# A change to a kernel

A Trainium2 kernel in raw Bass. Each change is traced through the code before it is run; then its result is given, and at the end why.

## The inputs

From the reference program:

~~~python
kernel_name = 'mk_conv_preact_d2_conv_nchw256_r2_5adcac'
_drawn_inputs = setup_inputs
def setup_inputs(seed: int=0):
    np.random.seed(seed)
    _w = jnp.asarray
    def _rec_inputs():
        import jax
        import jax.numpy as jnp
        _gk = jax.random.key(seed)
        x = -0.0003929 + 0.9999 * jax.random.normal(jax.random.fold_in(_gk, 1), (16, 128, 32, 32), jnp.float32)
        return x
    x = _rec_inputs()
    def _L0_conv_setup():
        import jax, jax.numpy as jnp
        import numpy as np
        from jax import lax
        BN_EPS = 1e-05
        key = jax.random.key(seed)
        ks = jax.random.split(key, 4)
        B, C1, H, W = (16, 128, 32, 32)
        E, C2, K = (4, 128, 3)
        x = jax.random.normal(ks[0], (B, C1, H, W), dtype=jnp.float32)
        w_route = jax.random.normal(ks[1], (E, C1), dtype=jnp.float32) * 0.02
        b_route = jnp.zeros((E,), dtype=jnp.float32)
        w_experts = jax.random.normal(ks[2], (E, C2, C1, K, K), dtype=jnp.float32) * 0.02
        bn_gamma = jnp.ones((C2,), dtype=jnp.float32)
        bn_beta = jnp.zeros((C2,), dtype=jnp.float32)
        bn_mean = jnp.zeros((C2,), dtype=jnp.float32)
        bn_var = jnp.ones((C2,), dtype=jnp.float32)
        return {'x': x, 'w_route': w_route, 'b_route': b_route, 'w_experts': w_experts, 'bn_gamma': bn_gamma, 'bn_beta': bn_beta, 'bn_mean': bn_mean, 'bn_var': bn_var}
    _L0_conv_all = _L0_conv_setup()
    _L0_conv_in = {k: v for k, v in _L0_conv_all.items() if k in ('w_route', 'b_route', 'w_experts', 'bn_gamma', 'bn_beta', 'bn_mean', 'bn_var')}
    del _L0_conv_all
    def _L1_conv_setup():
        import jax, jax.numpy as jnp
        import numpy as np
        key = jax.random.key(seed)
        kx, kw = jax.random.split(key)
        x = jax.random.normal(kx, (32, 128, 56, 56), dtype=jnp.float32)
        W = jax.random.normal(kw, (128, 128, 3, 3), dtype=jnp.float32)
        return {'x': x, 'W': W}
    _L1_conv_all = _L1_conv_setup()
    _L1_conv_in = {k: v for k, v in _L1_conv_all.items() if k in ('W',)}
    del _L1_conv_all
    return {'x': x, 'L0_conv_w_route': _L0_conv_in['w_route'], 'L0_conv_b_route': _L0_conv_in['b_route'], 'L0_conv_w_experts': _L0_conv_in['w_experts'], 'L0_conv_bn_gamma': _L0_conv_in['bn_gamma'], 'L0_conv_bn_beta': _L0_conv_in['bn_beta'], 'L0_conv_bn_mean': _L0_conv_in['bn_mean'], 'L0_conv_bn_var': _L0_conv_in['bn_var'], 'L1_conv_W': _L1_conv_in['W']}
def setup_inputs(seed=0):
    import zlib
    import numpy as np
    out = dict(_drawn_inputs(seed))
    spreads = {'L0_conv_b_route': (0.0, 0.381),
     'L0_conv_bn_gamma': (1.0, 0.2),
     'L0_conv_bn_beta': (0.0, 0.1),
     'L0_conv_bn_mean': (0.0, 0.1),
     'L0_conv_bn_var': (1.0, 0.2)}
    factors = {'L0_conv_w_route': 52.774}
    for name, (base, spread) in spreads.items():
        noise = np.random.default_rng([zlib.crc32(name.encode()), seed]).standard_normal(out[name].shape)
        drawn = base * np.exp(spread * noise) if base else spread * noise
        out[name] = jnp.asarray(drawn.astype(out[name].dtype))
    for name, factor in factors.items():
        out[name] = (out[name] * factor).astype(out[name].dtype)
    return out
~~~

## The kernel

This version passes the check below. Parts that the changes do not touch are left out, as marked.

~~~python
from contextlib import ExitStack
import numpy as np
import concourse.bass as bass
from concourse import mybir
F32 = mybir.dt.float32
F16 = mybir.dt.float16
I32 = mybir.dt.int32
ALU = mybir.AluOpType
ACT = mybir.ActivationFunctionType
B, C, H, W = 16, 128, 32, 32
E, K = 4, 3
HW = H * W
GSIZE = 4
PH = H + 2
KCO = K * C
BANK = 512
GN_EPS = 1e-5
BN_EPS = 1e-5
ACT_SCALE = 256.0
ROOT_HW = 32.0
TILES, TROWS = H // 4, 4
POINTS = 6
M1, M2, P1, P2, P0, PINF = range(POINTS)
INVERSE_SCALE = -1.0 / 6.0
K_ZERO, K_INF = -1.5, -6.0
G0, G2, G1 = 0, 1, 2
KX_ORDER = (1, 0, 2)
DIRECT_PARTS = ((G1, (1,)), (G1, (0, 2)), (G0, (0, 1, 2)), (G2, (0, 1, 2)))
TAP_ORDER = (4, 3, 5, 1, 0, 2, 7, 6, 8)
# ... lines 30 to 36 stand in the diff
FIRST_MIX = ((0, 1), (1, 1), (0, 2), (1, 2), (0, 3), (1, 3)) + tuple((p, x) for p in (2, 3) for x in (1, 2, 3))
P_GAMMA, P_BETA, P_MEAN, P_VAR, P_WROUTE, P_BROUTE, P_COLS = 0, 1, 2, 3, 4, 8, 12
def build(nc, x, w_experts, w_sign, params, out):
    x_v = x.rearrange("b c h w -> b c (h w)")
    out_v = out.rearrange("b c h w -> b c (h w)")
# ... lines 42 to 44 left out
    with ExitStack() as ctx:
        def sb(name, shape, dt=F32):
            return ctx.enter_context(nc.sbuf_tensor(name, shape, dt))
        def psum(name, shape):
            return ctx.enter_context(nc.psum_tensor(name, shape, F32))
        def sem(name):
            return ctx.enter_context(nc.semaphore(name))
        X = sb("X", [C, B * HW])
        we = sb("we", [C, E, K, KCO])
        U = [sb(f"U{p}", [C, K, KCO]) for p in range(RING)]
        UM = [sb(f"UM{p}", [C, 4, KCO]) for p in range(2)]
        even = sb("even", [C, 2, KCO])
        xn = [sb(f"xn{p}", [C, PH, W]) for p in range(RING)]
        e_rows = sb("e_rows", [C, TILES, TROWS, W])
        f_rows = sb("f_rows", [C, TILES, 2, W])
        V = [sb(f"V{p}", [C, TILES, POINTS, W]) for p in range(2)]
        minus = sb("minus", [C, BANK])
        sums = sb("sums", [C, TILES, 2, W])
        diffs = sb("diffs", [C, TILES, 2, W])
# ... lines 64 to 74 stand in the diff
        gge = sb("gge", [C, C])
        gsum = sb("gsum", [C, C])
# ... lines 77 to 83 stand in the diff
        bn_mscale = sb("bn_mscale", [C, 1])
        bn_shift = sb("bn_shift", [C, 1])
        bn_direct = sb("bn_direct", [C, 1])
        bn_tiles = sb("bn_tiles", [C, 1])
        bshare = sb("bshare", [C, E])
        wroute = sb("wroute", [C, E])
        parts = {i: sb(f"parts{i}", [C, n, 6]) for i, n in ((0, QUARTERS), (1, 2))}
# ... lines 91 to 96 stand in the diff
        last_spread = sb("last_spread", [C, 1])
        junk = {n: sb(f"junk_{n}", [C, HW]) for n in ("mean", "var", "mid")}
        warm_out = sb("warm_out", [C, 1])
        nm = sb("nm", [C, CHAINS, 2])
        var = sb("var", [C, CHAINS, 2])
        dev = sb("dev", [C, B])
        dev2 = sb("dev2", [C, CHAINS, 2])
        spread = sb("spread", [C, CHAINS, 2])
        ve = sb("ve", [C, CHAINS, 2])
        rstd = sb("rstd", [C, CHAINS, 2])
        nbias = sb("nbias", [C, CHAINS, 2])
# ... lines 108 to 112 left out
        pb = psum("pb", [C, TILES, 2, W])
        pa = psum("pa", [C, TILES, 2, W])
        pe_ = psum("pe_", [C, TILES, 2, W])
        pc = psum("pc", [C, 2, BANK])
        pd = psum("pd", [C, 2, BANK])
        ps = psum("ps", [C, BANK])
        x_quarter_loaded = [sem(f"x_quarter_loaded{q}") for q in range(QUARTERS)]
        x_loaded = {i: sem(f"x_loaded{i}") for i in range(1, B)}
        we_loaded = [sem(f"we_loaded{g}") for g in range(K)]
        ws_loaded = sem("ws_loaded")
        prm_loaded = sem("prm_loaded")
        zeroed = sem("zeroed")
# ... lines 125 to 131 left out
        ws_ready = sem("ws_ready")
# ... lines 133 to 135 left out
        nm_mid_ready = sem("nm_mid_ready")
        var_in_ready = sem("var_in_ready")
        var_mid_ready = sem("var_mid_ready")
        gnm_ready = sem("gnm_ready")
        dev_ready = sem("dev_ready")
        dev2_ready = sem("dev2_ready")
        spread_ready = sem("spread_ready")
        gvar_ready = sem("gvar_ready")
        ve_ready = sem("ve_ready")
        rstd_ready = sem("rstd_ready")
# ... lines 146 to 167 left out
        minus_ready = sem("minus_ready")
        sums_ready = sem("sums_ready")
        outer_ready = sem("outer_ready")
# ... lines 171 to 176 stand in the diff
        hi_ready = sem("hi_ready")
        hn_ready = sem("hn_ready")
        lo_ready = sem("lo_ready")
        conv_ready = sem("conv_ready")
        evacuated = sem("evacuated")
        h_stored = [sem(f"h_stored{i}") for i in range(B - LATE)]
        out_added = [sem("out_added0"), sem("out_added1")]
        out_ready = sem("out_ready")
        stored = sem("stored")
        ND = 1
        DVE_RESIDUAL = (0, B - 1)
        def img(i):
            return X[:, i * HW:(i + 1) * HW]
        def quarter(q):
            n = HW // QUARTERS
            return img(0)[:, q * n:(q + 1) * n]
        def flat(ap):
            return ap.rearrange("p a b -> p (a b)")
        def flat3(ap):
            return ap.rearrange("p t k w -> p (t k w)")
# ... lines 197 to 199 left out
        def rank(t):
            return max(t - ND, 0)
# ... lines 202 to 205 left out
        def kernel_part(u, part):
            g, taps = DIRECT_PARTS[part]
            row = u[:, g, :].rearrange("p (k n) -> p k n", k=K)
            return row[:, taps[0]:taps[-1] + 1:max(taps[-1] - taps[0], 2) if len(taps) == 2 else 1, :]
        def direct_bank(i):
            return (pc, pd)[i + 2 - ND]
        def cols(c):
            return (IN if c < LAG else MID), (2 if c < B else 1)
        def small_bank(c):
            return pc[:, c - 1, :] if c in (1, 2) else ps[:]
        def gnm(c, a, b):
            return small_bank(c)[:, 2 * c + a:2 * c + b]
        def gvar(c, a, b):
            return small_bank(c)[:, 64 + 2 * c + a:64 + 2 * c + b]
        def logits(c):
            return flat3(pa[:])[:, 0:E] if c == 0 else small_bank(c)[:, 128 + E * c:128 + E * (c + 1)]
        def dma_added_before(i):
            return sum(1 for j in range(i % 2, i, 2) if j not in DVE_RESIDUAL)
        def h_before(i):
            return sum(1 for j in DVE_RESIDUAL if j < i)
        def wait_h(eng, i):
            if i == B - 1:
                eng.wait_ge(h_ready, h_before(i) + 2)
            elif i in DVE_RESIDUAL:
                eng.wait_ge(h_ready, h_before(i) + 1)
            else:
                eng.wait_ge(added[i % 2], 16 * (dma_added_before(i) + 1))
# ... lines 233 to 252 stand in the diff
        @block.sync
        def _(sp):
            def load(i):
                sp.dma_start(img(i), x_v[i, :, :]).then_inc(x_loaded[i], 16)
            def load_row(slot, row):
                sp.dma_start(we[:, :, slot, :], we_v[:, row, :, :]).then_inc(we_loaded[slot], 16)
            for q in (0, 2):
                sp.dma_start(quarter(q), x_quarters[0, q, :, :]).then_inc(x_quarter_loaded[q], 16)
            sp.dma_start(prm[:], params).then_inc(prm_loaded, 16)
# ... lines 262 to 267 left out
            sp.dma_start(ws_raw[:], ws_v).then_inc(ws_loaded, 16)
            for i in range(4, B):
                sp.wait_ge(x_loaded[i - 3], 16)
                load(i)
            for i in range(B - LATE):
# ... lines 273 to 286 stand in the diff
            def power(c):
                a, b = cols(c)
                if c == 0:
                    pool.wait_ge(first_ve_ready, 1)
                else:
                    pool.wait_ge(ve_ready, c)
                g.tensor_tensor(rstd[:, c, a:b], ve[:, c, a:b], nhalf[:, a:b], ALU.pow).then_inc(rstd_ready, 1)
            def residual(i):
                pool.wait_ge(silu_ready, silus(i))
                g.dma_start(img(i), flat3(y[i % 2][:]), accum_op=ALU.add).then_inc(added[i % 2], 16)
            def add_output(i):
                pool.wait_ge(h_stored[i], 16)
                pool.wait_ge(evacuated, i + 1)
# ... lines 300 to 310 stand in the diff
            for c in range(LAG):
                power(c)
            for t in range(ND):
                if t not in DVE_RESIDUAL:
                    residual(t)
            for t in range(1, B + 1):
                power(t + LAG - 1)
                if 0 <= t - 2 < B - LATE:
                    add_output(t - 2)
                if ND <= t < B and t not in DVE_RESIDUAL:
                    residual(t)
        @block.tensor
        def _(pe):
            mm_ = nc.tensor.matmul
            def warm(products):
                for n in range(products):
                    mm_(pd[:, 0, 0:C], ones[:], ones[:], start=True, stop=True)
            def first_group_mean():
                pe.wait_ge(agg_ready, 1)
                mm_(gnm(0, IN, IN + 1), gneg[:], agg[0][:, 0:1], start=True, stop=True).then_inc(gnm_ready, 1)
            def group_means(c):
# ... lines 332 to 334 left out
                if a == MID:
# ... lines 336 to 341 left out
                mm_(gnm(c, a, b), gsum[:], nm[:, c, a:b], start=True, stop=True).then_inc(gnm_ready, 1)
            def group_vars(c):
                a, b = cols(c)
                if c == 0:
# ... lines 346 to 351 stand in the diff
                mm_(logits(i), ones[:], pooled[:, i, :], start=True, stop=True).then_inc(logits_ready, 1)
            def direct_part(i, part, half):
                slot, taps = DIRECT_PARTS[part]
                ky = {G0: 0, G1: 1, G2: 2}[slot]
                last = part == len(DIRECT_PARTS) - 1
# ... lines 357 to 360 left out
                pe.wait_ge(mixed, mixed_to(part, E - 1))
                r0, r1 = reach(ky, half * (H // 2), (half + 1) * (H // 2), H)
                rows = direct_bank(i)[:, half, :].rearrange("p (h w) -> p h w", w=W)
                for kx in taps:
                    c0, c1 = reach(kx, 0, W, W)
                    mm = mm_(rows[:, r0 - half * (H // 2):r1 - half * (H // 2), c0:c1],
                             U[i % RING][:, slot, kx * C:(kx + 1) * C],
                             xn[i % RING][:, r0 + ky:r1 + ky, c0 + kx - 1:c1 + kx - 1],
                             start=(part == 0), stop=(last and kx == taps[-1]))
                if last:
                    mm.then_inc(direct_ready, 1)
            def point(t, bank, j, k, weights):
                for n, kx in enumerate(KX_ORDER):
                    c0, c1 = reach(kx, 0, W, W)
                    mm = mm_(bank[:, :, j, c0:c1], weights[:, kx * C:(kx + 1) * C],
                             V[t % 2][:, :, k, c0 + kx - 1:c1 + kx - 1], start=(n == 0), stop=(n == K - 1))
                return mm
            def minus_points(t):
                r = rank(t)
                pe.wait_ge(v_ready, 5 * r + 2)
                wait(pe, minus_ready, r)
                for j, k in enumerate((M1, M2)):
                    pe.wait_ge(kernel_ready, 4 * r + k + 1)
                    mm = point(t, pb, j, k, UM[t % 2][:, k, :])
                mm.then_inc(m_ready, 1)
            def plus_points(t):
                r = rank(t)
                pe.wait_ge(v_ready, 5 * r + 4)
                wait(pe, sums_ready, 2 * r)
                for j, k in enumerate((P1, P2)):
                    pe.wait_ge(kernel_ready, 4 * r + k + 1)
                    mm = point(t, pa, j, k, UM[t % 2][:, k, :])
                mm.then_inc(m_ready, 1)
            def end_points(t):
                r = rank(t)
                pe.wait_ge(v_ready, 5 * r + 5)
                wait(pe, y_ready, 4 * r)
                for j, (k, slot) in enumerate(((P0, G0), (PINF, G2))):
                    mm = point(t, pe_, j, k, U[t % RING][:, slot, :])
                mm.then_inc(m_ready, 1)
            def product(i, part, tap, first, last):
# ... lines 402 to 410 stand in the diff
            def sign_half(i, part, half, taps=TAP_ORDER):
                if part == 0:
                    pe.wait_ge(hi_ready, 1 if i == half == 0 else his(i))
                    if half == 0:
                        wait(pe, evacuated, min(i, B - LATE))
                else:
# ... lines 417 to 438 stand in the diff
            first_group_mean()
            warm(WARM[1])
            group_vars(0)
# ... lines 442 to 493 left out
        def _(act):
# ... lines 495 to 517 left out
            def last_mean():
                i, c = B - 1, CHAINS - 1
                act.wait_ge(silu_ready, silus(i) - 1)
                activation(last_nm[:], ysum[:, i:i + 1], ACT.Identity, bias=nm[:, i, IN:IN + 1],
                           scale=-1.0 / (HW * ROOT_HW)).then_inc(last_nm_ready, 1)
                act.wait_ge(silu_ready, silus(i))
                act.wait_ge(last_nm_ready, 1)
                activation(nm[:, c, MID:MID + 1], last_ysum[:], ACT.Identity, bias=last_nm[:, 0:1],
                           scale=-1.0 / (HW * ROOT_HW)).then_inc(nm_mid_ready, 1)
            def last_variance():
                i, c = B - 1, CHAINS - 1
                act.wait_ge(nm_mid_ready, i + 1)
                for half in range(2):
                    act.wait_ge(h_ready, h_before(i) + half + 1)
                    wait(act, var_mid_ready, i + half)
                    activation(junk["mid"][:, 0:BANK], img(i)[:, half * BANK:(half + 1) * BANK], ACT.Square,
                               bias=nm[:, c, MID:MID + 1], scale=1.0 / ROOT_HW,
                               accum_out=(var[:, c, MID:MID + 1], last_var[:])[half]).then_inc(var_mid_ready, 1)
                    if half == 0:
# ... lines 537 to 539 left out
                        activation(last_spread[:], dev2[:, c, MID:MID + 1], ACT.Identity, bias=var[:, c, MID:MID + 1],
                                   scale=float(HW)).then_inc(last_spread_ready, 1)
                act.wait_ge(last_spread_ready, 1)
                act.wait_ge(var_mid_ready, i + 2)
                activation(spread[:, c, MID:MID + 1], last_spread[:], ACT.Identity,
                           bias=last_var[:, 0:1]).then_inc(spread_ready, 1)
            def squares(c):
                a, b = cols(c)
                act.wait_ge(gnm_ready, c + 1)
                if b > IN:
                    act.wait_ge(nm_in_ready, c + 1)
                if a == MID:
                    act.wait_ge(nm_mid_ready, c - LAG + 1)
                for k in range(a, b):
                    activation(dev2[:, c, k:k + 1], gnm(c, k, k + 1), ACT.Square, bias=nm[:, c, k:k + 1],
                               scale=-1.0 / ROOT_HW).then_inc(dev2_ready, 1)
            def add_variance(c, k):
# ... lines 557 to 562 left out
                activation(spread[:, c, k:k + 1], dev2[:, c, k:k + 1], ACT.Identity, bias=var[:, c, k:k + 1],
                           scale=float(HW)).then_inc(spread_ready, 1)
            def deviation(c):
                if c < B:
                    activation(dev[:, c:c + 1], gnm(c, IN, IN + 1), ACT.Identity, bias=nm[:, c, IN:IN + 1],
                               scale=-1.0 / ROOT_HW).then_inc(dev_ready, 1)
            def deviations(c):
                squares(c)
                deviation(c)
                for k in range(*cols(c)):
# ... lines 573 to 581 stand in the diff
                           scale=rstd[:, c, k:k + 1]).then_inc((nbias_mid_ready, nbias_in_ready)[k], 1)
            def pooled_plane(i):
                act.wait_ge(dev_ready, i)
                act.wait_ge(rstd_ready, i + 1)
                activation(zr[:, i:i + 1], dev[:, i:i + 1], ACT.Copy, scale=rstd[:, i, IN:IN + 1]) \
                    .then_inc(zr_ready, 1)
            def normalise(i):
                if i - RING >= ND:
                    act.wait_ge(v_ready, 5 * (rank(i - RING) + 1))
                elif i - RING >= 0:
                    act.wait_ge(direct_ready, 2 * (i - RING + 1))
                normalise_rows(i, 0, H)
            def normalise_rows(i, first, last):
                act.wait_ge(nbias_in_ready, i + 1)
                activation(xn[i % RING][:, 1 + first:1 + last, :],
                           img(i).rearrange("p (h w) -> p h w", h=H)[:, first:last, :], ACT.Identity,
                           bias=nbias[:, i, IN:IN + 1], scale=rstd[:, i, IN:IN + 1]).then_inc(xn_ready, 1)
            def routing(i):
                act.wait_ge(logits_ready, i + 1)
                activation(th[:, i, :], logits(i), ACT.Tanh, scale=0.5).then_inc(th_ready, 1)
                act.wait_ge(th_ready, i + 1)
                activation(route[:, i, :], th[:, i, :], ACT.Copy, bias=0.5, scale=0.5).then_inc(route_ready, 1)
# ... lines 604 to 621 left out
            def copy_minus(t):
                r = rank(t)
                act.wait_ge(m_ready, 3 * r + 1)
                wait(act, sums_ready, 2 * r)
                activation(minus[:], flat3(pb[:]), ACT.Copy).then_inc(minus_ready, 1)
            def silu(i):
                if i == 0:
                    act.wait_ge(bn_ready, 5)
                if i < ND:
                    act.wait_ge(direct_ready, 2 * (i + 1))
                    activation(flat3(y[i % 2][:]), flat(direct_bank(i)[:]), ACT.Silu, bias=bn_shift[:, 0:1],
                               scale=bn_direct[:, 0:1], accum_out=ysum[:, i:i + 1]).then_inc(silu_ready, 1)
                elif i < B - 1:
                    act.wait_ge(y_ready, 4 * (rank(i) + 1))
                    activation(flat3(y[i % 2][:]), flat3(y[i % 2][:]), ACT.Silu, bias=bn_shift[:, 0:1],
                               scale=bn_tiles[:, 0:1], accum_out=ysum[:, i:i + 1]).then_inc(silu_ready, 1)
                else:
                    for half in range(2):
                        act.wait_ge(y_ready, 4 * rank(i) + 4 + 2 * half)
                        part = flat3(y[i % 2][:, half * (TILES // 2):(half + 1) * (TILES // 2), :, :])
                        activation(part, part, ACT.Silu, bias=bn_shift[:, 0:1], scale=bn_tiles[:, 0:1],
                                   accum_out=(ysum[:, i:i + 1], last_ysum[:])[half]).then_inc(silu_ready, 1)
            def split_hi(i):
                c = i + LAG
# ... lines 646 to 653 stand in the diff
                c = i + LAG
# ... lines 655 to 660 stand in the diff
                    act.wait_ge(out_added[i % 2], 16 * (i // 2))
                activation(ev[i % 2][:], flat(pc[:]), ACT.Copy, scale=1.0 / ACT_SCALE).then_inc(evacuated, 1)
            for q in (1, 3):
# ... lines 664 to 670 stand in the diff
            mix_first_part(0, 1)
            normalise_rows(0, H // 2 + 1, H)
            deviations(1)
            mix_first_part(0, 2)
            variance(1)
            bias(1, IN)
# ... lines 677 to 686 left out
            bias(2, IN)
# ... lines 688 to 701 left out
            for t in range(1, B):
# ... lines 703 to 708 left out
                if t >= 2:
                    evacuate(t - 2)
                bias(c, MID)
                split_hi(t - 1)
                if c < B:
                    bias(c, IN)
                    pooled_plane(c)
                split_hn(t - 1)
# ... lines 717 to 725 left out
                    mix(c)
                if c + 1 < B:
                    var_in(c + 1)
# ... lines 729 to 737 stand in the diff
            def group_matrix():
                dve.wait_ge(gdist_ready, 1)
                v.tensor_scalar(gge[:], gdist[:], -float(GSIZE - 1), ROOT_HW / GSIZE, ALU.is_ge, ALU.mult) \
                 .then_inc(gge_ready, 1)
                dve.wait_ge(gge_ready, 1)
                v.scalar_tensor_tensor(out=gsum[:], in0=gdist[:], scalar=0.0, in1=gge[:], op0=ALU.is_le,
                                       op1=ALU.mult).then_inc(gmat_ready, 1)
                dve.wait_ge(gmat_ready, 1)
                v.tensor_scalar(gmat[:], gsum[:], 1.0 / ROOT_HW, None, ALU.mult).then_inc(gmat_ready, 1)
                v.tensor_scalar(gneg[:], gsum[:], -1.0 / ROOT_HW, None, ALU.mult).then_inc(gmat_ready, 1)
            def parameters():
                dve.wait_ge(prm_loaded, 16)
                v.tensor_scalar(bn_ve[:], prm[:, P_VAR:P_VAR + 1], BN_EPS, None, ALU.add).then_inc(bn_ve_ready, 1)
                v.tensor_scalar(bshare[:], prm[:, P_BROUTE:P_BROUTE + E], 1.0 / C, None, ALU.mult) \
                 .then_inc(route_prm_ready, 1)
                v.tensor_scalar(wroute[:], prm[:, P_WROUTE:P_WROUTE + E], -ROOT_HW / ACT_SCALE, None, ALU.mult) \
                 .then_inc(route_prm_ready, 1)
            def bn_factor():
                dve.wait_ge(bn_rs_ready, 1)
                v.tensor_tensor(bn_full[:], bn_rs[:], prm[:, P_GAMMA:P_GAMMA + 1], ALU.mult).then_inc(bn_ready, 1)
            def bn_scales():
                dve.wait_ge(bn_ready, 1)
                v.tensor_tensor(bn_mscale[:], bn_full[:], prm[:, P_MEAN:P_MEAN + 1], ALU.mult).then_inc(bn_ready, 1)
                v.tensor_scalar(bn_direct[:], bn_full[:], 1.0 / ACT_SCALE, None, ALU.mult).then_inc(bn_ready, 1)
# ... lines 762 to 890 left out
            def inverse_inner(t):
# ... lines 892 to 903 left out
                v.scalar_tensor_tensor(out=yt[:, :, 1, :], in0=diffs[:, :, 1, :], scalar=-0.5, in1=diffs[:, :, 0, :],
                                       op0=ALU.mult, op1=ALU.add).then_inc(y_ready, 1)
                v.tensor_tensor(yt[:, :, 2, :], sums[:, :, 0, :], sums[:, :, 1, :], ALU.subtract).then_inc(y_ready, 1)
            def inverse_outer(t):
                r, yt = rank(t), y[t % 2]
                dve.wait_ge(outer_ready, 2 * r + 2)
                dve.wait_ge(m_ready, 3 * r + 3)
                for a, b in ((0, TILES // 2), (TILES // 2, TILES)) if t == B - 1 else ((0, TILES),):
                    for k, row, scale in ((0, 0, K_ZERO), (1, 3, K_INF)):
                        v.scalar_tensor_tensor(out=yt[:, a:b, row, :], in0=pe_[:, a:b, k, :], scalar=scale,
                                               in1=outer[:, a:b, k, :], op0=ALU.mult, op1=ALU.add) \
                         .then_inc(y_ready, 1)
            def residual(i):
                dve.wait_ge(silu_ready, silus(i))
                v.tensor_tensor(img(i), flat3(y[i % 2][:]), img(i), ALU.add).then_inc(h_ready, 1)
            def residual_last():
                i = B - 1
                for half in range(2):
                    dve.wait_ge(silu_ready, silus(i) - 1 + half)
                    part = img(i)[:, half * BANK:(half + 1) * BANK]
                    rows = flat3(y[i % 2][:, half * (TILES // 2):(half + 1) * (TILES // 2), :, :])
                    v.tensor_tensor(part, rows, part, ALU.add).then_inc(h_ready, 1)
            def low_part(i):
                dve.wait_ge(hn_ready, i + 1)
# ... lines 928 to 940 stand in the diff
                part_stats(0, q)
            aggregate(0)
            parameters()
# ... lines 944 to 979 left out
            even_rows(1)
            kernel_rows(1, -1)
            kernel_rows(1, 1)
# ... lines 983 to 988 stand in the diff
                transform_plus(t + 1)
                transform_ends(t + 1)
# ... lines 991 to 994 left out
                low_part(t - 1)
                mix(t + 1, 2)
                pool_routes(t + LAG - 1)
                mix(t + 1, 3)
                even_rows(t + 1)
# ... lines 1000 to 1010 stand in the diff
    from concourse.bass_utils import run_bass_kernel_spmd
    lay = np.ascontiguousarray
# ... lines 1013 to 1022 left out
    out = nc.dram_tensor("out", (B, C, H, W), F32, kind="ExternalOutput").ap()
# ... lines 1024 to 1026 left out
~~~

## The check

Each version is built for the chip and then run in the instruction-level simulator with its race detector on. The run must end, and the outputs must be finite and agree with the reference within bounds. A version can fail by a data race, a semaphore race, a deadlock, NaN or inf, wrong values, a read of memory that it has not written, or a refusal by the build. The simulator fills memory that was never written with NaN and refuses most reads of bytes that still belong to an earlier tile.

## Change 1, to the kernel above

~~~diff
--- before.py
+++ after.py
@@ -30,7 +30,11 @@
 MID, IN = 0, 1
 LAG = 3
 CHAINS = B + LAG
-LATE = 2
+LATE = 1
+LAST_TILES = 6
+LAST_ROWS = LAST_TILES * TROWS
+LAST_REST = H - LAST_ROWS + 1
+LAST_SCALE = 64.0
 RING = 3
 QUARTERS = 4
 WARM = (9, 2, 4, 6, 1)
@@ -64,11 +68,13 @@
         outer = sb("outer", [C, TILES, 2, W])
         y = [sb(f"y{p}", [C, TILES, TROWS, W]) for p in range(2)]
         hn = sb("hn", [C, HW])
-        hi = [sb(f"hi{p}", [C, H, W], F16) for p in range(2)]
-        lo = [sb(f"lo{p}", [C, H, W], F16) for p in range(2)]
+        last_size = LAST_TILES * POINTS * W + LAST_REST * W
+        hi = [sb(f"hi{p}", [C, HW if p != (B - 1) % 2 else last_size], F16) for p in range(2)]
+        lo = [sb(f"lo{p}", [C, HW if p != (B - 1) % 2 else last_size], F16) for p in range(2)]
         ev = [sb(f"ev{p}", [C, HW]) for p in range(2)]
         ws_raw = sb("ws_raw", [C, K * KCO])
         ws = sb("ws", [C, K * KCO], F16)
+        wpoint = sb("wpoint", [C, 4, KCO], F16)
         prm = sb("prm", [C, P_COLS])
         ones = sb("ones", [C, C])
         gdist = sb("gdist", [C, C], I32)
@@ -77,7 +83,7 @@
         gmat = sb("gmat", [C, C])
         gneg = sb("gneg", [C, C])
         nhalf = sb("nhalf", [C, 2])
-        epsilon = sb("epsilon", [C, 1])
+        epsilon = sb("epsilon", [C, 2])
         bn_ve = sb("bn_ve", [C, 1])
         bn_rs = sb("bn_rs", [C, 1])
         bn_full = sb("bn_full", [C, 1])
@@ -91,6 +97,7 @@
         agg = {i: sb(f"agg{i}", [C, 2]) for i in (0, 1)}
         first_d = sb("first_d", [C, 1])
         first_dev = sb("first_dev", [C, E])
+        last_gm = sb("last_gm", [C, 1])
         last_nm = sb("last_nm", [C, 1])
         last_ysum = sb("last_ysum", [C, 1])
         last_var = sb("last_var", [C, 1])
@@ -171,6 +178,20 @@
         y_ready = sem("y_ready")
         silu_ready = sem("silu_ready")
         added = [sem("added0"), sem("added1")]
+        sign_even_ready = sem("sign_even_ready")
+        sign_points_ready = sem("sign_points_ready")
+        last_gm_ready = sem("last_gm_ready")
+        centred = sem("centred")
+        last_e_ready = sem("last_e_ready")
+        last_f_ready = sem("last_f_ready")
+        last_v_ready = sem("last_v_ready")
+        last_hi_ready = sem("last_hi_ready")
+        last_lo_ready = sem("last_lo_ready")
+        last_m_ready = sem("last_m_ready")
+        last_minus_ready = sem("last_minus_ready")
+        last_sums_ready = sem("last_sums_ready")
+        last_rows_ready = sem("last_rows_ready")
+        inner_added = sem("inner_added")
         last_nm_ready = sem("last_nm_ready")
         last_spread_ready = sem("last_spread_ready")
         h_ready = sem("h_ready")
@@ -233,20 +254,19 @@
         def silus(i):
             return i + 1 + (i == B - 1)
         def his(i):
-            return i + 2 + (i == B - 1)
+            return i + 2
+        def plane(part, i):
+            return part[i % 2][:, 0:HW].rearrange("p (h w) -> p h w", w=W)
+        def last_points(part):
+            n = LAST_TILES * POINTS * W
+            return part[(B - 1) % 2][:, 0:n].rearrange("p (t k w) -> p t k w", k=POINTS, w=W)
+        def last_rest(part):
+            n = LAST_TILES * POINTS * W
+            return part[(B - 1) % 2][:, n:n + LAST_REST * W].rearrange("p (h w) -> p h w", w=W)
         def columns_to(c):
             return sum(cols(k)[1] - cols(k)[0] for k in range(1, c + 1))
         def mixed_to(part, x):
             return FIRST_MIX.index((part, x)) + 1
-        def out_parts(i):
-            if i == B - 1:
-                return ((BANK, BANK + BANK // 2), (0, BANK), (BANK + BANK // 2, HW))
-            return ((0, BANK), (BANK, HW))
-        def conv_psum(first, last):
-            bank = first // BANK
-            if last - first < BANK and last == HW:
-                return flat3(pb[:])[:, 0:last - first]
-            return pc[:, bank, first - bank * BANK:last - bank * BANK]
         def reach(k, first, last, size):
             return max(first, 1 - k), min(last, size + 1 - k)
         block = ctx.enter_context(nc.Block())
@@ -273,14 +293,13 @@
                 wait_h(sp, i)
                 sp.dma_start(out_v[i, :, :], img(i)).then_inc(h_stored[i], 16)
             done = 0
-            for i in range(B - LATE, B):
-                for first, last in out_parts(i):
-                    done += 1
-                    sp.wait_ge(out_ready, done)
-                    sp.dma_start(out_v[i, :, first:last], img(i)[:, first:last]).then_inc(stored, 16)
+            for first, last, ready in ((0, LAST_ROWS * W, 2), (LAST_ROWS * W, HW, 3)):
+                done += 1
+                sp.wait_ge(out_ready, ready)
+                sp.dma_start(out_v[B - 1, :, first:last], img(B - 1)[:, first:last]).then_inc(stored, 16)
             sp.wait_ge(stored, 16 * done)
             for p in range(2):
-                sp.wait_ge(out_added[p], 16 * (B - LATE) // 2)
+                sp.wait_ge(out_added[p], 16 * ((B - LATE + 1 - p) // 2))
         @block.gpsimd
         def _(pool):
             g = nc.gpsimd
@@ -300,11 +319,12 @@
                 g.dma_start(out_v[i, :, :], ev[i % 2][:], accum_op=ALU.add).then_inc(out_added[i % 2], 16)
             g.memset(nhalf[:], -0.5).then_inc(zeroed, 1)
             g.memset(ones[:], 1.0).then_inc(zeroed, 1)
-            g.memset(epsilon[:], GN_EPS / ACT_SCALE ** 2).then_inc(zeroed, 1)
+            g.memset(epsilon[:, 0:1], GN_EPS / ACT_SCALE ** 2).then_inc(zeroed, 1)
             g.iota(gdist[:], [[GSIZE, C // GSIZE], [0, GSIZE]], base=0, channel_multiplier=-1) \
              .then_inc(gdist_ready, 1)
             for p in range(RING):
                 g.memset(xn[p][:, 0:PH:PH - 1, :], 0.0).then_inc(zeroed, 1)
+            g.memset(epsilon[:, 1:2], GN_EPS / LAST_SCALE ** 2).then_inc(zeroed, 1)
             pool.wait_ge(zeroed, 1)
             pool.wait_ge(bn_ve_ready, 1)
             g.tensor_tensor(bn_rs[:], bn_ve[:], nhalf[:, 0:1], ALU.pow).then_inc(bn_rs_ready, 1)
@@ -346,6 +366,8 @@
                     pe.wait_ge(first_spread_ready, 1)
                 else:
                     pe.wait_ge(spread_ready, columns_to(c))
+                if c == CHAINS - 1:
+                    pe.wait_ge(last_gm_ready, 1)
                 mm_(gvar(c, a, b), gmat[:], spread[:, c, a:b], start=True, stop=True).then_inc(gvar_ready, 1)
             def route_logits(i):
                 pe.wait_ge(pooled_ready, i + 1)
@@ -402,9 +424,9 @@
                 ky, kx = tap // K, tap % K
                 r0, r1 = reach(ky, first // W, last // W, H)
                 c0, c1 = reach(kx, 0, W, W)
-                rows = conv_psum(first, last).rearrange("p (h w) -> p h w", w=W)
+                rows = pc[:, first // BANK, 0:last - first].rearrange("p (h w) -> p h w", w=W)
                 mm = mm_(rows[:, r0 - first // W:r1 - first // W, c0:c1], ws[:, tap * C:(tap + 1) * C],
-                         (hi, lo)[part][i % 2][:, r0 + ky - 1:r1 + ky - 1, c0 + kx - 1:c1 + kx - 1],
+                         plane((hi, lo)[part], i)[:, r0 + ky - 1:r1 + ky - 1, c0 + kx - 1:c1 + kx - 1],
                          start=(part == 0 and tap == TAP_ORDER[0]), stop=(part == 1 and tap == TAP_ORDER[-1]))
                 if part == 1 and tap == TAP_ORDER[-1]:
                     mm.then_inc(conv_ready, 1)
@@ -417,22 +439,50 @@
                     pe.wait_ge(lo_ready, i + 1)
                 for tap in taps:
                     product(i, part, tap, half * BANK, (half + 1) * BANK)
+            def last_pair(part, n):
+                r = rank(B)
+                bank, points = ((pb, (M1, M2)), (pa, (P1, P2)), (pe_, (P0, PINF)))[n]
+                if part == 0:
+                    pe.wait_ge(last_hi_ready, n + 1)
+                    if n == 0:
+                        pe.wait_ge(sign_points_ready, 4)
+                        pe.wait_ge(minus_ready, r)
+                    elif n == 1:
+                        pe.wait_ge(sums_ready, 2 * r)
+                    else:
+                        pe.wait_ge(y_ready, 4 * r + 2)
+                else:
+                    pe.wait_ge(last_lo_ready, n + 1)
+                for j, k in enumerate(points):
+                    weights = ws[:, (k - P0) * 2 * KCO:((k - P0) * 2 + 1) * KCO] if k >= P0 else wpoint[:, k, :]
+                    for m, kx in enumerate(KX_ORDER):
+                        c0, c1 = reach(kx, 0, W, W)
+                        mm = mm_(bank[:, 0:LAST_TILES, j, c0:c1], weights[:, kx * C:(kx + 1) * C],
+                                 last_points((hi, lo)[part])[:, :, k, c0 + kx - 1:c1 + kx - 1],
+                                 start=(part == 0 and m == 0), stop=(part == 1 and m == K - 1))
+                if part == 1:
+                    mm.then_inc(last_m_ready, 1)
+            def last_direct(part):
+                (pe.wait_ge(last_hi_ready, 4) if part == 0 else pe.wait_ge(last_lo_ready, 4))
+                rows = pd[:, 0, 0:(H - LAST_ROWS) * W].rearrange("p (h w) -> p h w", w=W)
+                if part == 0:
+                    pe.wait_ge(silu_ready, 1)
+                for tap in TAP_ORDER:
+                    ky, kx = tap // K, tap % K
+                    r0, r1 = reach(ky, LAST_ROWS, H, H)
+                    c0, c1 = reach(kx, 0, W, W)
+                    first = r0 + ky - 1 - (LAST_ROWS - 1)
+                    mm = mm_(rows[:, r0 - LAST_ROWS:r1 - LAST_ROWS, c0:c1], ws[:, tap * C:(tap + 1) * C],
+                             last_rest((hi, lo)[part])[:, first:first + r1 - r0, c0 + kx - 1:c1 + kx - 1],
+                             start=(part == 0 and tap == TAP_ORDER[0]), stop=(part == 1 and tap == TAP_ORDER[-1]))
+                if part == 1:
+                    mm.then_inc(last_m_ready, 1)
             def sign_conv_last():
-                i = B - 1
-                one, two, three = out_parts(i)
-                for part, (first, last) in ((0, two), (0, one), (1, one), (1, two), (0, three), (1, three)):
-                    if part == 0 and (first, last) == two:
-                        pe.wait_ge(hi_ready, his(i) - 1)
-                        pe.wait_ge(out_ready, 1)
-                    if part == 0 and (first, last) == one:
-                        pe.wait_ge(hi_ready, his(i))
-                        pe.wait_ge(out_ready, 2)
-                    if part == 1 and (first, last) == one:
-                        pe.wait_ge(lo_ready, B)
-                    if part == 0 and (first, last) == three:
-                        pe.wait_ge(sums_ready, 2 * (B - ND))
-                    for tap in TAP_ORDER:
-                        product(i, part, tap, first, last)
+                for n in range(3):
+                    last_pair(0, n)
+                    last_pair(1, n)
+                last_direct(0)
+                last_direct(1)
             pe.wait_ge(zeroed, 2)
             warm(WARM[0])
             pe.wait_ge(gmat_ready, 3)
@@ -573,9 +623,10 @@
                     add_variance(c, k)
             def variance(c):
                 a, b = cols(c)
+                last = c == CHAINS - 1
                 act.wait_ge(gvar_ready, c + 1)
-                activation(ve[:, c, a:b], gvar(c, a, b), ACT.Identity, bias=epsilon[:, 0:1],
-                           scale=1.0 / ACT_SCALE ** 2).then_inc(ve_ready, 1)
+                activation(ve[:, c, a:b], gvar(c, a, b), ACT.Identity, bias=epsilon[:, last:last + 1],
+                           scale=1.0 / (LAST_SCALE if last else ACT_SCALE) ** 2).then_inc(ve_ready, 1)
             def bias(c, k):
                 act.wait_ge(rstd_ready, c + 1)
                 activation(nbias[:, c, k:k + 1], gnm(c, k, k + 1), ACT.Copy,
@@ -646,8 +697,8 @@
                 act.wait_ge(nbias_mid_ready, i + 1)
                 if i >= 2:
                     act.wait_ge(conv_ready, 2 * (i - 1))
-                for first, last in ((0, H // 2 + 1), (H // 2 + 1, H)) if i in (0, B - 1) else ((0, H),):
-                    activation(hi[i % 2][:, first:last, :], img(i).rearrange("p (h w) -> p h w", h=H)[:, first:last, :],
+                for first, last in ((0, H // 2 + 1), (H // 2 + 1, H)) if i == 0 else ((0, H),):
+                    activation(plane(hi, i)[:, first:last, :], img(i).rearrange("p (h w) -> p h w", h=H)[:, first:last, :],
                                ACT.Identity, bias=nbias[:, c, MID:MID + 1], scale=rstd[:, c, MID:MID + 1]) \
                         .then_inc(hi_ready, 1)
             def split_hn(i):
@@ -655,6 +706,21 @@
                 wait(act, lo_ready, i)
                 activation(hn[:], img(i), ACT.Identity, bias=nbias[:, c, MID:MID + 1],
                            scale=rstd[:, c, MID:MID + 1]).then_inc(hn_ready, 1)
+            def last_hi():
+                c = CHAINS - 1
+                act.wait_ge(rstd_ready, c + 1)
+                act.wait_ge(conv_ready, 2 * (B - 2))
+                for n, k in enumerate((M1, P1, P0)):
+                    act.wait_ge(last_v_ready, (2, 4, 5)[n])
+                    activation(last_points(hi)[:, :, k:k + 2, :], V[0][:, 0:LAST_TILES, k:k + 2, :], ACT.Copy,
+                               scale=rstd[:, c, MID:MID + 1]).then_inc(last_hi_ready, 1)
+                activation(last_rest(hi), xn[1][:, LAST_ROWS:H + 1, :], ACT.Copy,
+                           scale=rstd[:, c, MID:MID + 1]).then_inc(last_hi_ready, 1)
+            def last_copy_minus():
+                act.wait_ge(last_m_ready, 1)
+                act.wait_ge(sums_ready, 2 * rank(B))
+                activation(minus[:, 0:LAST_TILES * 2 * W], flat3(pb[:])[:, 0:LAST_TILES * 2 * W],
+                           ACT.Copy).then_inc(last_minus_ready, 1)
             def evacuate(i):
                 act.wait_ge(conv_ready, 2 * (i + 1))
                 if i >= 2:
@@ -664,7 +730,7 @@
                 act.dma_start(quarter(q), x_quarters[0, q, :, :]).then_inc(x_quarter_loaded[q], 16)
             act.wait_ge(zeroed, 1)
             activation(warm_out[:], nhalf[:, 0:1], ACT.Silu)
-            act.wait_ge(zeroed, 3 + RING)
+            act.wait_ge(zeroed, 4 + RING)
             bias(0, IN)
             routing(0)
             mix_first_part(0, 0)
@@ -729,9 +795,9 @@
             last_mean()
             last_variance()
             variance(CHAINS - 1)
-            bias(CHAINS - 1, MID)
-            split_hi(B - 1)
-            split_hn(B - 1)
+            last_hi()
+            evacuate(B - 2)
+            last_copy_minus()
         @block.vector
         def _(dve):
             v = nc.vector
@@ -928,13 +994,99 @@
                 dve.wait_ge(hi_ready, his(i))
                 if i >= 2:
                     dve.wait_ge(conv_ready, 2 * (i - 1))
-                v.tensor_tensor(flat(lo[i % 2][:]), hn[:], flat(hi[i % 2][:]), ALU.subtract).then_inc(lo_ready, 1)
-            def output_part(i, n):
-                first, last = out_parts(i)[n]
-                dve.wait_ge(conv_ready, 2 * i + 1 + n)
-                part = img(i)[:, first:last]
-                v.scalar_tensor_tensor(out=part, in0=conv_psum(first, last), scalar=1.0 / ACT_SCALE, in1=part,
-                                       op0=ALU.mult, op1=ALU.add).then_inc(out_ready, 1)
+                v.tensor_tensor(lo[i % 2][:, 0:HW], hn[:], hi[i % 2][:, 0:HW], ALU.subtract).then_inc(lo_ready, 1)
+            def sign_points():
+                dve.wait_ge(ws_ready, 1)
+                dve.wait_ge(conv_ready, 2 * (B - 2))
+                g = lambda row: ws[:, row * KCO:(row + 1) * KCO]
+                even_s = lo[(B - 1) % 2][:, 0:2 * KCO].rearrange("p (k n) -> p k n", k=2)
+                v.tensor_tensor(even_s[:, 0, :], g(0), g(2), ALU.add).then_inc(sign_even_ready, 1)
+                v.scalar_tensor_tensor(out=even_s[:, 1, :], in0=g(2), scalar=4.0, in1=g(0), op0=ALU.mult,
+                                       op1=ALU.add).then_inc(sign_even_ready, 1)
+                dve.wait_ge(sign_even_ready, 2)
+                for k, op, scale in ((M1, ALU.subtract, -2.0), (P1, ALU.add, 2.0)):
+                    v.tensor_tensor(wpoint[:, k, :], even_s[:, 0, :], g(1), op).then_inc(sign_points_ready, 1)
+                    v.scalar_tensor_tensor(out=wpoint[:, k + 1, :], in0=g(1), scalar=scale, in1=even_s[:, 1, :],
+                                           op0=ALU.mult, op1=ALU.add).then_inc(sign_points_ready, 1)
+            def centre_last():
+                i, c = B - 1, CHAINS - 1
+                dve.wait_ge(gnm_ready, c + 1)
+                v.tensor_scalar(last_gm[:], gnm(c, MID, MID + 1), 1.0, None, ALU.mult).then_inc(last_gm_ready, 1)
+                dve.wait_ge(last_gm_ready, 1)
+                dve.wait_ge(h_ready, h_before(i) + 2)
+                v.tensor_scalar(xn[1][:, 1:1 + H, :], img(i).rearrange("p (h w) -> p h w", h=H), last_gm[:, 0:1], None,
+                                ALU.add).then_inc(centred, 1)
+            def last_rows_of_points():
+                dve.wait_ge(centred, 1)
+                n = LAST_ROWS
+                v.scalar_tensor_tensor(out=flat3(e_rows[:, 0:LAST_TILES]), in0=flat(xn[1][:, 0:n, :]), scalar=-4.0,
+                                       in1=flat(xn[1][:, 2:2 + n, :]), op0=ALU.mult, op1=ALU.add) \
+                 .then_inc(last_e_ready, 1)
+                rows = lambda first: xn[1][:, first:first + n, :].rearrange("p (t k) w -> p t (k w)", k=TROWS)
+                v.tensor_tensor(f_rows[:, 0:LAST_TILES].rearrange("p t k w -> p t (k w)"), rows(2)[:, :, W:3 * W],
+                                rows(0)[:, :, W:3 * W], ALU.subtract).then_inc(last_f_ready, 1)
+            def last_transform():
+                er, fr, vi = e_rows[:, 0:LAST_TILES], f_rows[:, 0:LAST_TILES], V[0][:, 0:LAST_TILES]
+                dve.wait_ge(last_e_ready, 1)
+                dve.wait_ge(last_f_ready, 1)
+                for k, op, scale in ((M1, ALU.subtract, -2.0), (P1, ALU.add, 2.0)):
+                    v.tensor_tensor(vi[:, :, k, :], er[:, :, 2, :], er[:, :, 1, :], op).then_inc(last_v_ready, 1)
+                    v.scalar_tensor_tensor(out=vi[:, :, k + 1, :], in0=fr[:, :, 0, :], scalar=scale,
+                                           in1=fr[:, :, 1, :], op0=ALU.mult, op1=ALU.add).then_inc(last_v_ready, 1)
+                ew = er.rearrange("p t k w -> p t (k w)")
+                v.tensor_tensor(vi.rearrange("p t k w -> p t (k w)")[:, :, P0 * W:(PINF + 1) * W],
+                                ew[:, :, 2 * W:4 * W], ew[:, :, 0:2 * W], ALU.subtract).then_inc(last_v_ready, 1)
+            def last_low_parts():
+                c = CHAINS - 1
+                dve.wait_ge(rstd_ready, c + 1)
+                dve.wait_ge(sign_points_ready, 4)
+                for n, k in enumerate((M1, P1, P0)):
+                    dve.wait_ge(last_hi_ready, n + 1)
+                    dve.wait_ge(last_v_ready, (2, 4, 5)[n])
+                    v.scalar_tensor_tensor(out=last_points(lo)[:, :, k:k + 2, :], in0=V[0][:, 0:LAST_TILES, k:k + 2, :],
+                                           scalar=rstd[:, c, MID:MID + 1], in1=last_points(hi)[:, :, k:k + 2, :],
+                                           op0=ALU.mult, op1=ALU.subtract).then_inc(last_lo_ready, 1)
+                dve.wait_ge(last_hi_ready, 4)
+                v.scalar_tensor_tensor(out=last_rest(lo), in0=xn[1][:, LAST_ROWS:H + 1, :],
+                                       scalar=rstd[:, c, MID:MID + 1], in1=last_rest(hi), op0=ALU.mult,
+                                       op1=ALU.subtract).then_inc(last_lo_ready, 1)
+            def last_inverse():
+                n, scale = LAST_TILES * 2 * W, INVERSE_SCALE / LAST_SCALE
+                dve.wait_ge(last_minus_ready, 1)
+                dve.wait_ge(last_m_ready, 2)
+                v.tensor_tensor(flat3(sums[:])[:, 0:n], flat3(pa[:])[:, 0:n], minus[:, 0:n], ALU.add) \
+                 .then_inc(last_sums_ready, 1)
+                v.tensor_tensor(flat3(diffs[:])[:, 0:n], flat3(pa[:])[:, 0:n], minus[:, 0:n], ALU.subtract) \
+                 .then_inc(last_sums_ready, 1)
+                sm, df, yt = sums[:, 0:LAST_TILES], diffs[:, 0:LAST_TILES], y[0][:, 0:LAST_TILES]
+                wait_h(dve, B - 2)
+                dve.wait_ge(last_sums_ready, 1)
+                v.tensor_tensor(yt[:, :, 2, :], sm[:, :, 0, :], sm[:, :, 1, :], ALU.subtract) \
+                 .then_inc(last_rows_ready, 1)
+                v.scalar_tensor_tensor(out=yt[:, :, 0, :], in0=sm[:, :, 1, :], scalar=-0.25, in1=sm[:, :, 0, :],
+                                       op0=ALU.mult, op1=ALU.add).then_inc(last_rows_ready, 1)
+                dve.wait_ge(last_sums_ready, 2)
+                v.scalar_tensor_tensor(out=yt[:, :, 1, :], in0=df[:, :, 1, :], scalar=-0.5, in1=df[:, :, 0, :],
+                                       op0=ALU.mult, op1=ALU.add).then_inc(last_rows_ready, 1)
+                v.scalar_tensor_tensor(out=yt[:, :, 3, :], in0=df[:, :, 1, :], scalar=-2.0, in1=df[:, :, 0, :],
+                                       op0=ALU.mult, op1=ALU.add).then_inc(last_rows_ready, 1)
+                dve.wait_ge(last_rows_ready, 4)
+                part = img(B - 1)[:, 0:LAST_ROWS * W]
+                v.scalar_tensor_tensor(out=part, in0=flat3(yt), scalar=scale, in1=part, op0=ALU.mult, op1=ALU.add) \
+                 .then_inc(inner_added, 1)
+            def last_outputs():
+                dve.wait_ge(inner_added, 1)
+                dve.wait_ge(last_m_ready, 3)
+                rows = img(B - 1).rearrange("p (t k w) -> p t k w", k=TROWS, w=W)
+                for k, row, scale in ((0, 0, K_ZERO), (1, 3, K_INF)):
+                    part = rows[:, 0:LAST_TILES, row, :]
+                    v.scalar_tensor_tensor(out=part, in0=pe_[:, 0:LAST_TILES, k, :],
+                                           scalar=scale * INVERSE_SCALE / LAST_SCALE, in1=part,
+                                           op0=ALU.mult, op1=ALU.add).then_inc(out_ready, 1)
+                dve.wait_ge(last_m_ready, 4)
+                part = img(B - 1)[:, LAST_ROWS * W:HW]
+                v.scalar_tensor_tensor(out=part, in0=pd[:, 0, 0:(H - LAST_ROWS) * W], scalar=1.0 / LAST_SCALE,
+                                       in1=part, op0=ALU.mult, op1=ALU.add).then_inc(out_ready, 1)
             group_matrix()
             for q in range(QUARTERS):
                 dve.wait_ge(x_quarter_loaded[q], 16)
@@ -983,6 +1135,8 @@
             for t in range(1, B):
                 if t == 1:
                     residual(0)
+                if t == B - 1:
+                    sign_points()
                 all_rows(t + 1)
                 inner_rows(t + 1)
                 transform_minus(t + 1)
@@ -1000,11 +1154,12 @@
                 kernel_rows(t + 1, -1)
                 kernel_rows(t + 1, 1)
             residual_last()
-            output_part(B - 2, 0)
-            output_part(B - 2, 1)
-            low_part(B - 1)
-            for n in range(len(out_parts(B - 1))):
-                output_part(B - 1, n)
+            centre_last()
+            last_rows_of_points()
+            last_transform()
+            last_low_parts()
+            last_inverse()
+            last_outputs()
 def kernel(x, L0_conv_w_route, L0_conv_b_route, L0_conv_w_experts, L0_conv_bn_gamma, L0_conv_bn_beta,
            L0_conv_bn_mean, L0_conv_bn_var, L1_conv_W):
     import concourse.bacc as bacc
~~~

### Trace

1. Hunks in order.
 - Constants: LATE 2→1, LAST_TILES=6, LAST_ROWS=24, LAST_REST=9, LAST_SCALE=64.
 - SBUF: `hi[1]`/`lo[1]` grow to 1440 fp16, `wpoint`, `epsilon` gets 2 columns, `last_gm`. Fourteen semaphores.
 - Helpers `his`, `plane`, `last_points`, `last_rest`; `out_parts` and `conv_psum` go.
 - SP: image 14 goes through `h_stored`; image 15 is stored in two pieces.
 - Pool: second epsilon memset.
 - PE: `group_vars` waits `last_gm_ready`; `product` uses `plane` and `pc`; `last_pair` writes `pb`, `pa`, `pe_`; `last_direct` writes `pd`.
 - ACT: `variance` scale, `split_hi`, `last_hi`, `last_copy_minus`, `zeroed` wait, tail.
 - DVE: `sign_points`, `centre_last`, row transforms, low parts, inverse, outputs.

2. Space. In bytes per partition: X 65536, we 18432, U 13824, UM 12288, even 3072, xn 13056, e/f rows 6144, V 12288, minus/sums/diffs/outer 8192, y 8192, hn 4096, old hi/lo 8192, ev 8192, ws_raw and ws 6912, six 128-wide matrices 3072, junk 12288: 203776. Growth is 3072 + 1664 + 8 = 4744, giving 208520. The printed chain arrays (seven of 152 bytes) and dev add 1128: 209648. Some of those are left out, so this stays a small risk.

3. Counts. `zeroed`: nhalf, ones, epsilon, three xn edges, second epsilon = 7, and ACT waits `4 + RING` = 7. `out_added[0]` ends at 16*8 (images 0 to 14 even), `out_added[1]` at 16*7 (1 to 13 odd). SP waits `(16 - p) // 2`, which is 8 and 7. Image 15's `out_ready` reaches 2 after both boundary rows of the tiles and 3 after the rest; SP waits 2 and 3. These close.

4. Does the moved evacuation hang? `evacuate(14)` waits conv_ready 30 and out_added[0] 16*7, the images 0 to 12. `add_output(14)` at t=16 waits evacuated 15 and h_stored[14]. `power(18)` precedes it and needs `variance(18)`, which ACT issues before `evacuate(14)`. PE's wait on `last_gm_ready` needs only gnm(18) and DVE's earlier work. No cycle among the printed lines. The PE main loop is left out, so the exact trip in which conv_ready reaches 28 for `sign_points` is unseen.

5. Scratch reuse. `sign_points` writes 768 elements of `lo[1]` after conv_ready 28, the end of image 13, its last reader. Low part 14 uses `lo[0]`; `last_low_parts` waits `sign_points_ready` 4 before overwriting. `wpoint` is complete before PE passes its wait for 4. `hi[1]` is overwritten only after conv_ready 28. V[0] last belonged to image 14, whose points finished before DVE passed m_ready 45 in `inverse_outer(15)`. xn[1] last belonged to image 13. y[0] is guarded by `wait_h(dve, B - 2)`, which covers the accumulate DMA's read.

6. PSUM reuse. For r = 15, `minus_ready` 15 frees pb, `sums_ready` 30 frees pa. y_ready totals 14*4 + 2 inner + 4 outer = 62 = `4 * r + 2`, so pe_ is free. `pd` was read by silu(0), covered by silu_ready 1. `minus` is rewritten after sums_ready 30. The gvar(18) matmul in ps waits for DVE's `last_gm` read. ACT's square of gnm(18) also reads ps, and no printed line orders it against that DVE read. The Trainium skill's PSUM page names read-with-read overlap in one bank as a collision, so this is a possible fault on some timings. `activation(junk["mid"]...)` waits for the first half of `residual_last`, while the gm read follows both halves, so the overlap is possible, not certain.

7. Transform algebra. xn row r+2 minus 4 times row r gives e; e2±e1, f1±2f0, e2−e0 and e3−e1 are the six F(4,3) input points. Weights: g0+g2∓g1, g0+4g2∓2g1, g0, g2, with `ws` row 0 for P0 and row 2 for PINF. With scale −1/6, the outputs S1−S2/4, D1−D2/2, S1−S2, D1−2·D2, plus 0.25·P0 and 1·PINF, are the correct inverse. Centring: nm is −mean/32 and gsum is 32/4, so gnm is minus the group mean and adding it centres. rstd carries 64, removed by `/ LAST_SCALE`. Peak fp16 values of a few thousand fit.

8. `last_direct`. xn rows 24..32 are image rows 23..31. Tap ky=0 gives first 0; ky=2 gives r1=31 and first=2, with 7 rows, ending at 9. Tap 4 starts and covers the whole region, and nothing else starts a group in pd bank 0 until tap 8 of part 1. Correct.

9. `last_pair` flags. Does each accumulation survive from part 0 to part 1? The call order is `last_pair(0, n)` then `last_pair(1, n)`, with the flag `start=(part == 0 and m == 0)`. `pb` is [C, 8, 2, 32] fp32 = 512 words = 2 KiB, exactly one bank, and j=0 and j=1 are interleaved in it.
 For n=0:
 - part 0, j=0 (M1): kx=1 with start, kx=0 and 2 add. The hi product of M1 is in place with bits set.
 - part 0, j=1 (M2): kx=1 with start. The skill's PSUM page says a first matmul clears the bits over the whole 2 KiB bank on every quadrant written, leaving data. M1's bits are now clear.
 - part 1, j=0 (M1): kx=1 with start false, covering all 32 columns of each of the six tiles. The bits are clear, so it overwrites: the hi product is lost. kx=0 and 2 add to lo only.
 - part 1, j=1 (M2): its bits are still set, so it adds correctly.

10. Could something restore order between them? The passing `point` finishes all three taps of j=0 before j=1 starts, so its finished group loses nothing. In `last_pair` both groups stay open across the part boundary, and no line reseeds j=0. The same happens in pa (P1) and pe_ (P0). PE runs matmuls in program order, so this holds on every schedule.

11. Effect. M1, P1 and P0 hold only the fp16 residual product, about 2^-11 of the real one. Then `sums[0]` and `diffs[0]` lose nearly all of P1±M1, and row 0 loses 0.25·P0. Rows 0 to 23 of image 15 are finite, with errors as large as the convolution of 1152 signed terms. Row 24 onward is right.

12. Ranking: certain on every schedule is the cleared written bits in step 9, on a chip giving wrong numbers without an error. The read overlap on ps and the space margin are only possible. The forecast is a run that ends with finite but wrong values in the last image.

Verdict before the run: it gives wrong values (chance of passing: 4 in 100).

### Result

The version failed with a data race.

~~~text
PsumBankConflict: PSUM bank conflict (core 0): Activation READ(ps) and the earlier DVE READ(ps) both use PSUM bank 7, partitions 0-31, and nothing orders them: the earlier instruction is DVE instruction #444 and engine Activation is only synchronized with DVE instructions through #442.
Prior Instruction I-3352 : DVE TensorScalarPtr wait:S[gnm_ready]>=19 out=[dt.float32@last_gm_set:[[1, 128], [1, 1]]] in=[dt.float32@ps_set+36:[[512, 128], [1, 1]], 1] op0=AluOpType.mult reverse0=False op1=AluOpType.bypass reverse1=False apply_transpose=False is_tensor_scalar_addr=False is_scalar_tensor_tensor=False is_tensor_tensor_scan=False negate_second_output=False  update:S[last_gm_ready]++1
Current Instruction I-2510 : ACT Activation wait:S[nm_mid_ready]>=16 out=[dt.float32@dev2_set+36:[[38, 128], [1, 1]]] in=[dt.float32@ps_set+36:[[512, 128], [1, 1]], dt.float32@nm_set+36:[[38, 128], [1, 1]], -0.03125, 0] func=ActivationFunctionType.Square  update:S[dev2_ready]++1
~~~

## Why change 1 failed

Another version passed the same check. Against the failing version:

~~~diff
--- before.py
+++ after.py
@@ -366,8 +366,6 @@
                     pe.wait_ge(first_spread_ready, 1)
                 else:
                     pe.wait_ge(spread_ready, columns_to(c))
-                if c == CHAINS - 1:
-                    pe.wait_ge(last_gm_ready, 1)
                 mm_(gvar(c, a, b), gmat[:], spread[:, c, a:b], start=True, stop=True).then_inc(gvar_ready, 1)
             def route_logits(i):
                 pe.wait_ge(pooled_ready, i + 1)
@@ -459,7 +457,7 @@
                         c0, c1 = reach(kx, 0, W, W)
                         mm = mm_(bank[:, 0:LAST_TILES, j, c0:c1], weights[:, kx * C:(kx + 1) * C],
                                  last_points((hi, lo)[part])[:, :, k, c0 + kx - 1:c1 + kx - 1],
-                                 start=(part == 0 and m == 0), stop=(part == 1 and m == K - 1))
+                                 start=(part == j == m == 0), stop=(part == j == 1 and m == K - 1))
                 if part == 1:
                     mm.then_inc(last_m_ready, 1)
             def last_direct(part):
@@ -596,6 +594,8 @@
             def squares(c):
                 a, b = cols(c)
                 act.wait_ge(gnm_ready, c + 1)
+                if c == CHAINS - 1:
+                    act.wait_ge(last_gm_ready, 1)
                 if b > IN:
                     act.wait_ge(nm_in_ready, c + 1)
                 if a == MID:
~~~

The message names the pair. On DVE, `centre_last` issues `v.tensor_scalar(last_gm[:], gnm(c, MID, MID + 1), ...)` behind `gnm_ready` 19. On ACT, `squares(18)` reads the same PSUM value for `dev2`, with `nm_mid_ready` 16 among its waits. Both address `ps` at column 2*18 = 36, in bank 7. Both can follow the group-mean matmul, but neither waits for the other. ACT's `h_ready` waits reach back only to `residual_last`; #442 is likely its first half. The wait the change added, `pe.wait_ge(last_gm_ready, 1)` in `group_vars`, orders the later gvar matmul after the DVE read and does nothing for ACT.

Hunk 3 puts `act.wait_ge(last_gm_ready, 1)` before the ACT read, a real cure. Hunk 1 drops the PE wait, which is then implied: the last spread needs `dev2`, so `spread_ready` reaches its count only after the DVE read.

The deciding rule, stated by the skill's PSUM page and enforced by the message, is that two engines may not use one bank and quadrant unordered, two reads included. If the reads overlap, a chip raises `PSUM_COLLISION` and readers mostly get wrong data. Whether they overlap on a given run is timing, not run.

The trace in hindsight. Step 6 found the pair and that no line orders it, then dismissed it as "possible, not certain", and step 12 ranked it below the lost accumulation. That assumed a race needs a likely overlap in time. The check runs a race detector, which needs only a missing order, and it meets this pair before the outputs are compared. The code already showed this: `squares` has no wait on `last_gm_ready`, and ACT's `h_ready` waits cover only `residual_last`, which precedes the `last_gm` read on DVE.

Step 9 stands as reasoning. `start=(part == 0 and m == 0)` makes the j=1 group clear j=0's bits in `pb`, `pa` and `pe_` while j=0 still awaits part 1. The wrong values are not run, since the race stopped the version first. The passing version lacks this fault: hunk 2 uses `part == j == m == 0`, so j=1 first finds cleared bits and overwrites. The recounted space sum in step 2 holds (209648 bytes), and so do the counts in steps 3 and 6.

To carry over. When a change adds a read of a PSUM value on a second engine, find the wait that orders it against every existing reader of that bank and quadrant, since waiting on the same producer is not enough. Rank an unordered pair above wrong values, because the race detector needs no actual overlap.
